# A change to a kernel

A Trainium2 kernel in Tile for eight cores. Each change is traced through the code before it is run; then its result is given, and at the end why.

## The inputs

From the reference program:

~~~python
kernel_name = 'mk_adaln_d1_jaxref_r4_8b40f5'
~~~

The reference program's inputs, by name, type and shape, before any split over the cores:

~~~text
L0_attn_x: bfloat16 [4, 1024, 256]
L0_attn_Wq: bfloat16 [256, 256]
L0_attn_bq: bfloat16 [256]
L0_attn_Wk: bfloat16 [256, 256]
L0_attn_bk: bfloat16 [256]
L0_attn_Wv: bfloat16 [256, 256]
L0_attn_bv: bfloat16 [256]
L0_ffn_gate_w: bfloat16 [256, 8]
L0_ffn_dense_1_w: bfloat16 [8, 1024, 256]
L0_ffn_dense_1_b: bfloat16 [8, 1024]
L0_ffn_dense_2_w: bfloat16 [8, 256, 512]
L0_ffn_dense_2_b: bfloat16 [8, 256]
L0_c: bfloat16 [4, 256]
L0_wmod: bfloat16 [256, 1536]
~~~

## The kernel

This version passes the check below.

~~~python
import numpy as np
import ml_dtypes
from concourse import mybir
import concourse.bass as bass
from concourse.libnrt import ArmIdentity, PhysicalAddress, get_dma_mask_from_physical
BF = mybir.dt.bfloat16
F32 = mybir.dt.float32
F16 = mybir.dt.float16
U16 = mybir.dt.uint16
U32 = mybir.dt.uint32
I32 = mybir.dt.int32
A = mybir.ActivationFunctionType
OP = mybir.AluOpType
AX = mybir.AxisListType
C = 168
NS = 8 * C
GROUPS = [[0, 1, 2, 3, 4], [5, 6, 7]]
CORES = [list(range(8))]
def input_shard_spec():
    return {
        "L0_attn_x": (("core_a", "core_b"), "hbm", None),
        "L0_c": (("core_a", "core_b"), None),
        "L0_ffn_dense_1_w": ("core_a", ("core_b", "hbm"), None),
        "L0_ffn_dense_2_w": ("core_a", None, ("core_b", "hbm")),
    }
def _bf_consts():
    e = np.arange(256)
    f = np.arange(129)
    ang = 2 * np.pi * np.outer(e, f) / 256.0
    Fm = np.zeros((256, 260))
    Fm[:, 0:129] = np.cos(ang)
    Fm[:, 129] = np.cos(ang[:, 1])
    Fm[:, 130:259] = -np.sin(ang)
    Fm[:, 130] = 0.0
    Fm[:, 258] = 0.0
    Fm[:, 259] = -np.sin(ang[:, 1])
    d = np.arange(256)
    IA = 2 * np.cos(2 * np.pi * np.outer(np.arange(128), d) / 256.0)
    IA[0] = 1.0
    IB = -2 * np.sin(2 * np.pi * np.outer(np.arange(128), d) / 256.0)
    IB[0] = (-1.0) ** d
    IF = np.stack([IA, IB]) / 256.0
    p = np.arange(128)
    tri = (p[:, None] <= p[None, :]).astype(float)
    tris = (p[:, None] < p[None, :]).astype(float)
    io = np.tile(1.0 + np.arange(C)[None, :], (128, 1))
    rest = np.concatenate([np.eye(128), tri, tris, IF.transpose(1, 0, 2).reshape(128, 512), io], axis=1)
    return (Fm.reshape(2, 128, 260).transpose(1, 0, 2).reshape(128, 520).astype(ml_dtypes.bfloat16),
            rest.astype(ml_dtypes.bfloat16))
def _h_consts():
    p = np.arange(128)
    b16 = (p[:, None] % 16 == p[None, :] % 16).astype(float)
    oj = (p[:, None] // 16 == np.arange(8)[None, :]).astype(float)
    return np.concatenate([b16, oj], axis=1).astype(np.float16)
def _f_consts():
    io8 = np.arange(8)
    ce = np.zeros((2, 8))
    inn = np.zeros((2, 8))
    zz = np.zeros((2, 8))
    for g, es in enumerate(GROUPS):
        for i, e in enumerate(es):
            ce[g, e] = i * C - len(es) * C
            inn[g, e] = 1.0
        zz[g] = len(es) * C
    row = np.concatenate([io8, ce.reshape(-1), inn.reshape(-1), zz.reshape(-1)])
    return np.tile(row[None, :], (128, 1)).astype(np.float32)
def _pm_consts():
    t = np.zeros((8, 8, 128))
    for r in range(8):
        if r % 2 == 1:
            t[r, r - 1, :] = 1.0
    return t.reshape(64, 128).astype(ml_dtypes.bfloat16)
def _route(arm):
    base = int(arm) // 8 * 8
    phys = {ArmIdentity(base + j, n=256).logical % 8: (base + j) % 128 for j in range(8)}
    rank = arm.logical % 8
    dst = PhysicalAddress.from_phys(phys[0], node_id=arm.node_id_4)
    if rank == 0:
        return rank, dst, [bin(get_dma_mask_from_physical(phys[r], phys[0])).count("1") for r in range(1, 8)]
    return rank, dst, get_dma_mask_from_physical(phys[rank], phys[0])
def kernel(tc, ins, outs):
    nc = tc.nc
    x = ins["L0_attn_x"]
    with (
        tc.sbuf_pool(name="const", bufs=1) as cp,
        tc.sbuf_pool(name="work", bufs=2) as wp,
        tc.psum_pool(name="ps", bufs=1) as ps,
    ):
        nbuf = {"A": 4, "B": 2, "C": 2}
        def bank(shape, dt=F32, tag="A"):
            n = int(np.prod(shape[1:]))
            t = ps.tile([128, 512 if dt == F32 else 1024], dt, name="bank" + tag, tag="bank" + tag, bufs=nbuf[tag])
            v = t[:shape[0], :n]
            if len(shape) == 3:
                v = v.rearrange("p (a b) -> p a b", a=shape[1])
            return v
        nc.scalar.preload_act_table_set("natural_log_exp_and_others")
        pid = nc.sync.partition_id()
        c0, c1 = _bf_consts()
        xt = cp.tile([128, 4, 256], BF, name="xt")
        nc.sync.dma_start(out=xt[:], in_=x[0].rearrange("(t p) d -> p t d", p=128))
        cF = cp.tile([128, 520], BF, name="cF")
        nc.scalar.dma_start(out=cF[:], in_=nc.inline_tensor(c0, name="cFd")[:])
        wq = cp.tile([128, 3, 2, 256], BF, name="wq")
        for i, n in enumerate(["Wq", "Wk", "Wv"]):
            (nc.sync, nc.scalar, nc.sync)[i].dma_start(out=wq[:, i], in_=ins["L0_attn_" + n][:, :].rearrange("(k p) d -> p k d", p=128))
        rows = cp.tile([44, 256], BF, name="rows")
        for i, n in enumerate(["bq", "bk", "bv"]):
            nc.scalar.dma_start(out=rows[i:i + 1, :], in_=ins["L0_attn_" + n][None, :])
        nc.scalar.dma_start(out=rows[3:4, :], in_=ins["L0_c"][:, :])
        cb = cp.tile([128, 384 + 512 + C], BF, name="cb")
        nc.sync.dma_start(out=cb[:], in_=nc.inline_tensor(c1, name="cbd")[:])
        wm = cp.tile([128, 2, 1536], BF, name="wm")
        wmv = ins["L0_wmod"][:, :].rearrange("(k p) m -> p k m", p=128)
        nc.sync.dma_start(out=wm[:, :, 0:512], in_=wmv[:, :, 0:512])
        nc.scalar.dma_start(out=rows[4:12, :], in_=ins["L0_ffn_dense_2_b"][:, :])
        nc.scalar.dma_start(out=rows[12:44, :], in_=ins["L0_ffn_dense_1_b"][:, :].rearrange("e (j c) -> (e j) c", c=256))
        w1 = cp.tile([128, 4, 2, 256], BF, name="w1")
        nc.sync.dma_start(out=w1[:], in_=ins["L0_ffn_dense_1_w"][:, :, :].rearrange("e (f g) d -> f e g d", g=2))
        w2 = cp.tile([128, 4, 2, 128], BF, name="w2")
        nc.sync.dma_start(out=w2[:], in_=ins["L0_ffn_dense_2_w"][:, :, :].rearrange("e (t p) f -> p e t f", p=128))
        nc.sync.dma_start(out=wm[:, :, 512:1536], in_=wmv[:, :, 512:1536])
        gw = cp.tile([128, 2, 8], BF, name="gw")
        nc.scalar.dma_start(out=gw[:], in_=ins["L0_ffn_gate_w"][:, :].rearrange("(t p) e -> p t e", p=128))
        hc = cp.tile([128, 136], F16, name="hc")
        nc.scalar.dma_start(out=hc[:], in_=nc.inline_tensor(_h_consts(), name="hcd")[:])
        fc = cp.tile([128, 56], F32, name="fc")
        nc.scalar.dma_start(out=fc[:], in_=nc.inline_tensor(_f_consts(), name="fcd")[:])
        pm = cp.tile([8, 128], BF, name="pm")
        pmd = nc.inline_tensor(_pm_consts(), name="pmd")
        nc.sync.dma_start(out=pm[:], in_=pmd[bass.ds(pid * 8, 8), :])
        Fm = cF[:].rearrange("p (k f) -> p k f", k=2)
        ident = cb[:, 0:128]
        tri = cb[:, 128:256]
        tris = cb[:, 256:384]
        IFc = cb[:, 384:896].rearrange("p (k f) -> p k f", k=2)
        iota1 = cb[:, 896:896 + C]
        b16 = hc[:, 0:128]
        oj = hc[:, 128:136]
        io8 = fc[:, 0:8]
        ceg = fc[:, 8:24].rearrange("p (g e) -> p g e", g=2)
        ing = fc[:, 24:40].rearrange("p (g e) -> p g e", g=2)
        zg = fc[:, 40:56].rearrange("p (g e) -> p g e", g=2)
        ones = cp.tile([128, 128], BF, name="ones")
        nc.vector.memset(ones[:], 1.0)
        eps5 = cp.tile([128, 1], F32, name="eps5")
        nc.vector.memset(eps5[:], 1e-5)
        eps8 = cp.tile([128, 1], F32, name="eps8")
        nc.vector.memset(eps8[:], 1e-8)
        tiny = cp.tile([128, 1], F32, name="tiny")
        nc.vector.memset(tiny[:], 1e-19)
        st1 = cp.tile([128, 4, 6], F32, name="st1")
        mv1 = cp.tile([128, 4, 2], F32, name="mv1")
        for t in range(4):
            nc.vector.bn_stats(out=st1[:, t], in_=xt[:, t])
        for t in range(4):
            nc.vector.bn_aggr(out=mv1[:, t], in_=st1[:, t])
        def rstd_of(mv, n, nm):
            l = wp.tile([128, n], F32, name="lnv" + nm)
            r = cp.tile([128, n], F32, name="rstd" + nm)
            nc.scalar.activation(l[:], mv, A.Ln, bias=eps5[:])
            nc.scalar.activation(r[:], l[:], A.Exp, scale=-0.5)
            return r
        rp = bank([128, 24], BF, tag="C")
        for k in range(2):
            nc.tensor.transpose(rp[:, 12 * k:12 * k + 12], rows[0:12, 128 * k:128 * k + 128], ident[0:12, 0:12])
        rT = cp.tile([128, 2, 12], BF, name="rT")
        nc.vector.tensor_copy(out=rT[:], in_=rp.rearrange("p (k a) -> p k a", k=2))
        rp2 = bank([128, 2, 44], BF, tag="C")
        for g in range(2):
            nc.tensor.transpose(rp2[:, g], rows[0:44, g:256:2], ident[0:44, 0:44])
        b1c = cp.tile([128, 2, 32], F32, name="b1c")
        nc.vector.tensor_copy(out=b1c[:], in_=rp2[:, :, 12:44])
        b1v = cp.tile([128, 32], F32, name="b1v")
        nc.vector.tensor_scalar(out=b1v[:], in0=b1c[:, 1], scalar1=1.0, scalar2=None, op0=OP.add)
        sc = cp.tile([128, 2], BF, name="sc")
        scn = cp.tile([128, 2], F32, name="scn")
        sce = cp.tile([128, 2], F32, name="sce")
        nc.vector.tensor_scalar(out=scn[:], in0=rT[:, :, 3], scalar1=-1.0, scalar2=80.0, op0=OP.mult, op1=OP.min)
        nc.scalar.activation(sce[:], scn[:], A.Exp)
        nc.vector.tensor_scalar(out=sce[:], in0=sce[:], scalar1=1.0, scalar2=None, op0=OP.add)
        nc.vector.reciprocal(out=scn[:], in_=sce[:])
        nc.vector.tensor_tensor(out=sc[:], in0=scn[:], in1=rT[:, :, 3], op=OP.mult)
        rstd1 = rstd_of(mv1[:, :, 1], 4, "a")
        xn = cp.tile([128, 4, 256], BF, name="xn")
        for t in range(4):
            nc.vector.tensor_scalar(out=xn[:, t], in0=xt[:, t], scalar1=mv1[:, t, 0:1], scalar2=rstd1[:, t:t + 1],
                                    op0=OP.subtract, op1=OP.mult)
        Aw = cp.tile([128, 3, 2, 260], BF, name="Aw")
        for j in range(3):
            for dt in range(2):
                pa = bank([128, 260])
                for k in range(2):
                    nc.tensor.matmul(pa, lhsT=wq[:, j, k, 128 * dt:128 * dt + 128], rhs=Fm[:, k], start=k == 0, stop=k == 1)
                if (j + dt) % 2:
                    nc.scalar.copy(Aw[:, j, dt], pa)
                else:
                    nc.vector.tensor_copy(out=Aw[:, j, dt], in_=pa)
        brow = cp.tile([1, 3, 260], BF, name="brow")
        for j in range(3):
            pb = bank([1, 260], tag="C")
            for k in range(2):
                nc.tensor.matmul(pb, lhsT=rT[:, k, j:j + 1], rhs=Fm[:, k], start=k == 0, stop=k == 1)
            nc.scalar.copy(brow[:, j], pb)
        def modcols(chunks, nm):
            pmn = bank([128, 2 * len(chunks)], tag="B")
            for i, ch in enumerate(chunks):
                for dt in range(2):
                    for k in range(2):
                        nc.tensor.matmul(pmn[:, 2 * i + dt:2 * i + dt + 1],
                                         lhsT=wm[:, k, 256 * ch + 128 * dt:256 * ch + 128 * dt + 128],
                                         rhs=sc[:, k:k + 1], start=k == 0, stop=k == 1)
            m = cp.tile([128, len(chunks), 2], F32, name="mod" + nm)
            nc.vector.tensor_copy(out=m[:], in_=pmn.rearrange("p (a b) -> p a b", b=2))
            return m
        m1 = modcols([0, 1], "a")
        ca1 = cp.tile([128, 2], F32, name="ca1")
        nc.vector.tensor_scalar(out=ca1[:], in0=m1[:, 1], scalar1=1.0, scalar2=None, op0=OP.add)
        hT = cp.tile([128, 2, 512], BF, name="hT")
        pt = bank([128, 2, 512], BF, tag="B")
        for t in range(4):
            for dt in range(2):
                nc.tensor.transpose(pt[:, dt, 128 * t:128 * t + 128], xn[:, t, 128 * dt:128 * dt + 128], ident)
        nc.vector.tensor_scalar(out=hT[:, 0], in0=pt[:, 0], scalar1=ca1[:, 0:1], scalar2=m1[:, 0, 0:1], op0=OP.mult, op1=OP.add)
        nc.scalar.activation(hT[:, 1], pt[:, 1], A.Identity, bias=m1[:, 0, 1:2], scale=ca1[:, 1:2])
        wsend = cp.tile([128, 4, 768], BF, name="wsend")
        wr = cp.tile([128, 4, 8, 768], BF, name="wr")
        def wtrans(i):
            pw = bank([128, 768], BF, tag="C")
            for dt in range(2):
                for g in range(2):
                    o = (dt * 2 + g) * 128
                    nc.tensor.transpose(pw[:, o:o + 128], w1[:, i, g, 128 * dt:128 * dt + 128], ident)
            for t in range(2):
                nc.tensor.transpose(pw[:, 512 + 128 * t:640 + 128 * t], w2[:, i, t], ident)
            nc.vector.tensor_copy(out=wsend[:, i, 0:512], in_=pw[:, 0:512])
            nc.scalar.mul(wsend[:, i, 512:768], pw[:, 512:768], 1.0 / 1.702)
        for i in range(4):
            wtrans(i)
        def wgather(i):
            with tc.collective(replica_groups=CORES, shared_outs=[wr[:, i]], sems=1) as cc:
                (recv,) = cc.sems
                inc = cc.remote_dma_broadcast_einops(wr[:, i], wsend[:, i], remote_sem=recv, repeat="R p f -> S p R f")
                cc.wait_inc(recv, inc, acquire=[wr[:, i]])
        wgather(0)
        qh = cp.tile([128, 4, 2, 130], BF, name="qh")
        X = cp.tile([128, 4, 2, 130], BF, name="X")
        for t in range(4):
            z = wp.tile([128, 3, 260], BF, name="z")
            for j in range(3):
                pz = bank([128, 260])
                for dt in range(2):
                    nc.tensor.matmul(pz, lhsT=hT[:, dt, 128 * t:128 * t + 128], rhs=Aw[:, j, dt], start=dt == 0, stop=False)
                nc.tensor.matmul(pz, lhsT=ones[0:1, :], rhs=brow[0:1, j], start=False, stop=True)
                nc.scalar.copy(z[:, j], pz)
            sq = wp.tile([128, 3, 260], BF, name="sq")
            nc.vector.tensor_tensor(out=sq[:], in0=z[:], in1=z[:], op=OP.mult)
            m2 = wp.tile([128, 3, 130], BF, name="m2")
            nc.vector.tensor_tensor(out=m2[:], in0=sq[:, :, 0:130], in1=sq[:, :, 130:260], op=OP.add)
            lm = wp.tile([128, 3, 130], F32, name="lm")
            nc.scalar.activation(lm[:], m2[:], A.Ln, bias=tiny[:])
            mg = wp.tile([128, 3, 130], F32, name="mg")
            nc.scalar.activation(mg[:], lm[:], A.Exp, scale=0.5)
            u = wp.tile([128, 3, 130], F32, name="u")
            nc.scalar.activation(u[:], mg[:], A.Ln, bias=eps8[:])
            nc.vector.tensor_tensor(out=u[:, 1], in0=u[:, 1], in1=u[:, 2], op=OP.add)
            r = wp.tile([128, 2, 130], BF, name="r")
            nc.scalar.activation(r[:], u[:, 0:2], A.Exp, scale=-1.0)
            zz = z[:].rearrange("p j (h f) -> p j h f", h=2)
            nc.vector.tensor_tensor(out=qh[:, t], in0=zz[:, 0], in1=r[:, 0:1].broadcast_to([128, 2, 130]), op=OP.mult)
            kn = wp.tile([128, 2, 130], BF, name="kn")
            nc.vector.tensor_tensor(out=kn[:], in0=zz[:, 1], in1=r[:, 1:2].broadcast_to([128, 2, 130]), op=OP.mult)
            t1 = wp.tile([128, 2, 130], BF, name="t1")
            t2 = wp.tile([128, 2, 130], BF, name="t2")
            nc.vector.tensor_tensor(out=t1[:], in0=kn[:], in1=zz[:, 2, 0:1].broadcast_to([128, 2, 130]), op=OP.mult)
            nc.vector.tensor_tensor(out=t2[:], in0=kn[:], in1=zz[:, 2, 1:2].broadcast_to([128, 2, 130]), op=OP.mult)
            nc.vector.tensor_tensor(out=X[:, t, 0], in0=t1[:, 0], in1=t2[:, 1], op=OP.subtract)
            nc.vector.tensor_tensor(out=X[:, t, 1], in0=t1[:, 1], in1=t2[:, 0], op=OP.add)
        Xf = X[:].rearrange("p t h f -> p t (h f)")
        pe = bank([1, 260], tag="B")
        for t in range(4):
            nc.tensor.matmul(pe, lhsT=ones[:, 0:1], rhs=Xf[:, t], start=t == 0, stop=t == 3)
        ex = cp.tile([1, 2, 260], BF, name="ex")
        nc.vector.tensor_copy(out=ex[:, 0], in_=pe)
        nc.vector.tensor_tensor(out=ex[:, 1], in0=pe, in1=ex[:, 0], op=OP.subtract)
        exr = cp.tile([8, 520], BF, name="exr")
        with tc.collective(replica_groups=CORES, shared_outs=[exr[:]], sems=1) as cc:
            (recv,) = cc.sems
            inc = cc.remote_dma_broadcast_einops(exr[:], ex[:].rearrange("p a f -> p (a f)"), remote_sem=recv,
                                                 repeat="R p f -> S (R p) f")
            cc.wait_inc(recv, inc, acquire=[exr[:]])
        for i in range(1, 4):
            wgather(i)
        m2c = modcols([3, 4, 5], "b")
        cb1 = cp.tile([128, 2], F32, name="cb1")
        nc.vector.tensor_scalar(out=cb1[:], in0=m2c[:, 1], scalar1=1.0, scalar2=None, op0=OP.add)
        def gclamp(out, g, shape, nm):
            s = cp.tile(shape, F32, name="gs" + nm)
            a = cp.tile(shape, F32, name="ga" + nm)
            nc.vector.tensor_scalar(out=s[:], in0=g, scalar1=0.0, scalar2=2.0, op0=OP.is_ge, op1=OP.mult)
            nc.vector.scalar_tensor_tensor(out=a[:], in0=s[:], scalar=-1.0, in1=g, op0=OP.add, op1=OP.mult)
            nc.vector.tensor_scalar(out=a[:], in0=a[:], scalar1=0.25, scalar2=None, op0=OP.max)
            nc.vector.scalar_tensor_tensor(out=out, in0=s[:], scalar=-1.0, in1=a[:], op0=OP.add, op1=OP.mult)
        gbc = cp.tile([128, 2], F32, name="gbc")
        gclamp(gbc[:], m2c[:, 2], [128, 2], "b")
        b2c = cp.tile([128, 2, 8], F32, name="b2c")
        nc.vector.tensor_copy(out=b2c[:], in_=rT[:, :, 4:12])
        pga = bank([128, 256], tag="B")
        for k in range(2):
            nc.tensor.matmul(pga, lhsT=sc[:, k:k + 1].broadcast_to([128, 128]), rhs=wm[:, k, 512:768], start=k == 0, stop=k == 1)
        gar = cp.tile([128, 256], F32, name="gar")
        gclamp(gar[:], pga, [128, 256], "a")
        IFg = cp.tile([128, 2, 256], BF, name="IFg")
        for k in range(2):
            nc.vector.tensor_tensor(out=IFg[:, k], in0=IFc[:, k], in1=gar[:], op=OP.mult)
        x2 = cp.tile([128, 4, 256], F32, name="x2")
        xn2 = cp.tile([128, 4, 256], BF, name="xn2")
        oh = cp.tile([128, 2, 4, 8], F32, name="oh")
        mk = cp.tile([128, 4, 8], BF, name="mk")
        v8 = cp.tile([128, 4, 8], F32, name="v8")
        i8 = cp.tile([128, 4, 8], U32, name="i8")
        pos = cp.tile([128, 4, 8], F32, name="pos")
        D = cp.tile([128, 4, 8, C], BF, name="D")
        for t in range(4):
            S = bank([128, 260])
            nc.tensor.matmul(S, lhsT=tri, rhs=Xf[:, t], start=True, stop=False)
            for tt in range(t):
                nc.tensor.matmul(S, lhsT=ones[:], rhs=Xf[:, tt], start=False, stop=False)
            nc.tensor.matmul(S, lhsT=pm[:], rhs=exr[:, 0:260], start=False, stop=False)
            nc.tensor.matmul(S, lhsT=pm[:], rhs=exr[:, 260:520], start=False, stop=True)
            sb = wp.tile([128, 2, 130], BF, name="sb")
            nc.scalar.copy(sb[:], S.rearrange("p (h f) -> p h f", h=2))
            t1 = wp.tile([128, 2, 130], BF, name="t1")
            t2 = wp.tile([128, 2, 130], BF, name="t2")
            nc.vector.tensor_tensor(out=t1[:], in0=sb[:], in1=qh[:, t, 0:1].broadcast_to([128, 2, 130]), op=OP.mult)
            nc.vector.tensor_tensor(out=t2[:], in0=sb[:], in1=qh[:, t, 1:2].broadcast_to([128, 2, 130]), op=OP.mult)
            Y = wp.tile([128, 2, 130], BF, name="Y")
            nc.vector.tensor_tensor(out=Y[:, 0], in0=t1[:, 0], in1=t2[:, 1], op=OP.add)
            nc.vector.tensor_tensor(out=Y[:, 1], in0=t1[:, 1], in1=t2[:, 0], op=OP.subtract)
            nc.vector.tensor_copy(out=Y[:, 1, 0:1], in_=Y[:, 0, 128:129])
            py = bank([128, 2, 128], BF, tag="C")
            for k in range(2):
                nc.tensor.transpose(py[:, k], Y[:, k, 0:128], ident)
            YT = wp.tile([128, 2, 128], BF, name="YT")
            nc.scalar.copy(YT[:], py)
            po = bank([128, 256], tag="B")
            nc.tensor.matmul(po, lhsT=ident, rhs=xt[:, t], start=True, stop=False)
            for k in range(2):
                nc.tensor.matmul(po, lhsT=YT[:, k], rhs=IFg[:, k], start=False, stop=k == 1)
            st2 = wp.tile([128, 6], F32, name="st2")
            nc.vector.bn_stats(out=st2[:], in_=po)
            mv2 = wp.tile([128, 2], F32, name="mv2")
            nc.vector.bn_aggr(out=mv2[:], in_=st2[:])
            nc.scalar.copy(x2[:, t], po)
            r2 = rstd_of(mv2[:, 1:2], 1, "b%d" % t)
            nc.vector.tensor_scalar(out=xn2[:, t], in0=po, scalar1=mv2[:, 0:1], scalar2=r2[:], op0=OP.subtract, op1=OP.mult)
            ph = bank([128, 2, 128], BF, tag="C")
            for k in range(2):
                nc.tensor.transpose(ph[:, k], xn2[:, t, 128 * k:128 * k + 128], ident)
            h2T = wp.tile([128, 2, 128], BF, name="h2T")
            nc.vector.tensor_scalar(out=h2T[:, 0], in0=ph[:, 0], scalar1=cb1[:, 0:1], scalar2=m2c[:, 0, 0:1], op0=OP.mult, op1=OP.add)
            nc.scalar.activation(h2T[:, 1], ph[:, 1], A.Identity, bias=m2c[:, 0, 1:2], scale=cb1[:, 1:2])
            pg = bank([128, 8])
            for k in range(2):
                nc.tensor.matmul(pg, lhsT=h2T[:, k], rhs=gw[:, k], start=k == 0, stop=k == 1)
            gts = wp.tile([128, 8], F32, name="gts")
            nc.vector.tensor_copy(out=gts[:], in_=pg)
            nc.vector.max_with_indices(out_max=v8[:, t], out_indices=i8[:, t], in_=gts[:])
            idf = wp.tile([128, 2], F32, name="idf")
            nc.vector.tensor_copy(out=idf[:], in_=i8[:, t, 0:2])
            for k in range(2):
                nc.vector.tensor_scalar(out=oh[:, k, t], in0=io8, scalar1=idf[:, k:k + 1], scalar2=None, op0=OP.is_equal)
            nc.vector.tensor_tensor(out=mk[:, t], in0=oh[:, 0, t], in1=oh[:, 1, t], op=OP.add)
            pp = bank([128, 8])
            nc.tensor.matmul(pp, lhsT=tris, rhs=mk[:, t], start=True, stop=t == 0)
            for tt in range(t):
                nc.tensor.matmul(pp, lhsT=ones[:], rhs=mk[:, tt], start=False, stop=tt == t - 1)
            pq = wp.tile([128, 8], BF, name="pq")
            nc.vector.scalar_tensor_tensor(out=pq[:], in0=pp, scalar=1.0, in1=mk[:, t], op0=OP.add, op1=OP.mult)
            nc.scalar.copy(pos[:, t], pp)
            nc.vector.tensor_tensor(out=D[:, t], in0=iota1[:, None, :].broadcast_to([128, 8, C]),
                                    in1=pq[:, :, None].broadcast_to([128, 8, C]), op=OP.is_equal)
        wk = cp.tile([128, 2, 4], F32, name="wk")
        dv = cp.tile([128, 4], F32, name="dv")
        nc.vector.tensor_tensor(out=dv[:], in0=v8[:, :, 1], in1=v8[:, :, 0], op=OP.subtract)
        ed = cp.tile([128, 4], F32, name="ed")
        nc.scalar.activation(ed[:], dv[:], A.Exp)
        nc.vector.tensor_scalar(out=dv[:], in0=ed[:], scalar1=1.0, scalar2=None, op0=OP.add)
        nc.vector.reciprocal(out=wk[:, 0], in_=dv[:])
        nc.vector.tensor_tensor(out=wk[:, 1], in0=wk[:, 0], in1=ed[:], op=OP.mult)
        ok = cp.tile([128, 4, 8], F32, name="ok")
        nc.gpsimd.tensor_scalar(out=ok[:], in0=pos[:], scalar1=float(C), scalar2=None, op0=OP.is_lt)
        s4 = [128, 4, 8]
        sl = cp.tile([128, 2, 2, 4], F32, name="sl")
        for g in range(2):
            va = cp.tile(s4, F32, name="va%d" % g)
            vb = cp.tile(s4, F32, name="vb%d" % g)
            nc.gpsimd.tensor_tensor(out=va[:], in0=pos[:], in1=ceg[:, g, None, :].broadcast_to(s4), op=OP.add)
            nc.gpsimd.tensor_tensor(out=vb[:], in0=ok[:], in1=ing[:, g, None, :].broadcast_to(s4), op=OP.mult)
            nc.gpsimd.tensor_tensor(out=va[:], in0=va[:], in1=vb[:], op=OP.mult)
            tm = cp.tile([128, 2, 4, 8], F32, name="tm%d" % g)
            for k in range(2):
                nc.gpsimd.tensor_tensor(out=tm[:, k], in0=va[:], in1=oh[:, k], op=OP.mult)
            nc.vector.tensor_reduce(out=sl[:, g], in_=tm[:], axis=AX.X, op=OP.add)
        slf = cp.tile([128, 2, 8], F32, name="slf")
        nc.gpsimd.tensor_tensor(out=slf[:], in0=sl[:].rearrange("p g k t -> p g (k t)"), in1=zg, op=OP.add)
        W = cp.tile([128, 16, 8], F16, name="W")
        nc.gpsimd.tensor_tensor(out=W[:], in0=oj[:, None, :].broadcast_to([128, 16, 8]),
                                in1=slf[:].rearrange("p g a -> p (g a)")[:, :, None].broadcast_to([128, 16, 8]), op=OP.mult)
        pc = bank([128, 128], tag="B")
        nc.tensor.matmul(pc, lhsT=b16, rhs=W[:].rearrange("p a b -> p (a b)"), start=True, stop=True)
        idC = cp.tile([128, 2, 2, 32], U16, name="idC")
        nc.vector.tensor_scalar(out=idC[:], in0=pc.rearrange("p (g k a) -> p g k a", g=2, k=2), scalar1=2.0, scalar2=None, op0=OP.mult)
        hg = cp.tile([128, 2, NS], BF, name="hg")
        ys = []
        for g, es in enumerate(GROUPS):
            y = cp.tile([128, len(es) * C + 8, 2], BF, name="y%d" % g)
            nc.gpsimd.memset(y[:, len(es) * C:], 0.0)
            ys.append(y)
        b2g = cp.tile([128, 2, 8], F32, name="b2g")
        for k in range(2):
            nc.vector.tensor_scalar(out=b2g[:, k], in0=b2c[:, k], scalar1=gbc[:, k:k + 1], scalar2=None, op0=OP.mult)
        def disp(e0, e1):
            n = (e1 - e0) * C
            pd = [bank([128, n], tag="C") for _ in range(2)]
            for dt in range(2):
                for t in range(4):
                    nc.tensor.matmul(pd[dt], lhsT=xn2[:, t, 128 * dt:128 * dt + 128], rhs=D[:, t, e0:e1].rearrange("p e c -> p (e c)"),
                                     start=t == 0, stop=t == 3)
            nc.vector.tensor_scalar(out=hg[:, 0, C * e0:C * e1], in0=pd[0], scalar1=cb1[:, 0:1], scalar2=m2c[:, 0, 0:1], op0=OP.mult, op1=OP.add)
            nc.scalar.activation(hg[:, 1, C * e0:C * e1], pd[1], A.Identity, bias=m2c[:, 0, 1:2], scale=cb1[:, 1:2])
        hhs = {}
        def up(e):
            i, a = e % 4, e // 4
            gsb = wp.tile([128, 4, C], BF, name="gsb")
            vsb = wp.tile([128, 4, C], BF, name="vsb")
            for jp in range(2):
                pg = bank([128, 2, C])
                pv = bank([128, 2, C])
                for g, pb in ((0, pg), (1, pv)):
                    for jj in range(2):
                        j = 2 * jp + jj
                        for dt in range(2):
                            o = (dt * 2 + g) * 128
                            nc.tensor.matmul(pb[:, jj], lhsT=wr[:, i, 4 * a + j, o:o + 128], rhs=hg[:, dt, C * e:C * e + C], start=dt == 0, stop=dt == 1)
                for jj in range(2):
                    j = 2 * jp + jj
                    nc.scalar.activation(gsb[:, j], pg[:, jj], A.Identity, bias=b1c[:, 0, 4 * e + j:4 * e + j + 1])
                    nc.vector.tensor_scalar(out=vsb[:, j], in0=pv[:, jj], scalar1=b1v[:, 4 * e + j:4 * e + j + 1], scalar2=10.0,
                                            op0=OP.add, op1=OP.min)
            nc.vector.tensor_scalar(out=gsb[:], in0=gsb[:], scalar1=9.0, scalar2=None, op0=OP.min)
            ssb = wp.tile([128, 4, C], BF, name="ssb")
            nc.scalar.activation(ssb[:], gsb[:], A.Silu, scale=1.702)
            hh = wp.tile([128, 4, C], BF, name="hh")
            nc.vector.scalar_tensor_tensor(out=hh[:], in0=vsb[:], scalar=-8.0, in1=ssb[:], op0=OP.max, op1=OP.mult)
            hhs[e] = hh
        def down(e):
            i, a = e % 4, e // 4
            hh = hhs.pop(e)
            g = 0 if e in GROUPS[0] else 1
            o = GROUPS[g].index(e) * C
            py = bank([128, 2, C], tag="B")
            for dt in range(2):
                for j in range(4):
                    nc.tensor.matmul(py[:, dt], lhsT=wr[:, i, 4 * a + j, 512 + 128 * dt:640 + 128 * dt], rhs=hh[:, j], start=j == 0, stop=j == 3)
            nc.scalar.activation(ys[g][:, o:o + C, 0], py[:, 0], A.Identity, bias=b2g[:, 0, e:e + 1], scale=gbc[:, 0:1])
            nc.vector.tensor_scalar(out=ys[g][:, o:o + C, 1], in0=py[:, 1], scalar1=gbc[:, 1:2], scalar2=b2g[:, 1, e:e + 1], op0=OP.mult, op1=OP.add)
        gk = [[None, None], [None, None]]
        def gather(g):
            for k in range(2):
                gt = cp.tile([128, 512, 2], BF, name="gk%d%d" % (g, k))
                nc.gpsimd.indirect_copy(gt[:], ys[g][:], idC[:, g, k], i_know_this_is_slow=True)
                gk[g][k] = gt
        with tc.manual_schedule(engines={mybir.EngineType.PE}):
            disp(0, 1)
            up(0)
            disp(1, 4)
            for e in range(1, 8):
                up(e)
                if e == 2:
                    disp(4, 7)
                if e == 5:
                    disp(7, 8)
                down(e - 1)
                if e - 1 == GROUPS[0][-1]:
                    gather(0)
            down(7)
            gather(1)
        ot = cp.tile([128, 4, 256], BF, name="ot")
        for t in range(4):
            pk = bank([128, 2, 256])
            for k in range(2):
                for dt in range(2):
                    for g in range(2):
                        nc.tensor.matmul(pk[:, k, 128 * dt:128 * dt + 128], lhsT=gk[g][k][:, 128 * t:128 * t + 128, dt], rhs=ident,
                                         start=g == 0, stop=g == 1)
            nc.vector.scalar_tensor_tensor(out=x2[:, t], in0=pk[:, 0], scalar=wk[:, 0, t:t + 1], in1=x2[:, t], op0=OP.mult, op1=OP.add)
            nc.vector.scalar_tensor_tensor(out=ot[:, t], in0=pk[:, 1], scalar=wk[:, 1, t:t + 1], in1=x2[:, t], op0=OP.mult, op1=OP.add)
        og = cp.tile([128, 4, 8, 256], BF, name="og")
        ov = outs[0][:, :, :].rearrange("b (h t p) d -> p t (b h) d", p=128, t=4)
        with tc.collective(replica_groups=CORES, shared_outs=[og[:]], sems=4) as cc:
            for arm in tc.SwitchCoreId([mybir.EngineType.Pool, mybir.EngineType.SP], n=256):
                rank, dst, masks = _route(arm)
                if rank == 0:
                    cc.wait_entry_barrier(synchronizes=[og[:]])
                for t in range(4):
                    if rank == 0:
                        cc.wait_inc(cc.sems[t], sum(masks), acquire=[og[:, t]])
                        nc.sync.dma_start(out=ov[:, t, 0], in_=ot[:, t])
                        nc.sync.dma_start(out=ov[:, t, 1:8], in_=og[:, t, 1:8])
                    else:
                        cc.remote_dma(og[:, t, rank], ot[:, t], remote_sem=cc.sems[t], pid=dst.pnc, routing_id=dst.rid,
                                      dma_engine_mask=masks)
~~~

## The check

Each version is built for the chip and then run in the instruction-level simulator with its race detector on. The run must end, and the outputs must be finite and agree with the reference within bounds. A version can fail by a data race, a semaphore race, a deadlock, NaN or inf, wrong values, a read of memory that it has not written, or a refusal by the build. The simulator fills memory that was never written with NaN and refuses most reads of bytes that still belong to an earlier tile. Tile gives a tile its slot at its first write; tiles of one tag take their slots in the order in which the code first writes them, while other ready work may be reordered; a deadlock over slots is found when the kernel is built.

## Change 1, to the kernel above

~~~diff
--- before.py
+++ after.py
@@ -43,7 +43,7 @@
     p = np.arange(128)
     tri = (p[:, None] <= p[None, :]).astype(float)
     tris = (p[:, None] < p[None, :]).astype(float)
-    io = np.tile(1.0 + np.arange(C)[None, :], (128, 1))
+    io = np.tile(1.0 + np.repeat(np.arange(C), 8)[None, :], (128, 1))
     rest = np.concatenate([np.eye(128), tri, tris, IF.transpose(1, 0, 2).reshape(128, 512), io], axis=1)
     return (Fm.reshape(2, 128, 260).transpose(1, 0, 2).reshape(128, 520).astype(ml_dtypes.bfloat16),
             rest.astype(ml_dtypes.bfloat16))
@@ -86,10 +86,9 @@
         tc.sbuf_pool(name="work", bufs=2) as wp,
         tc.psum_pool(name="ps", bufs=1) as ps,
     ):
-        nbuf = {"A": 4, "B": 2, "C": 2}
-        def bank(shape, dt=F32, tag="A"):
+        def bank(shape, tag, dt=F32):
             n = int(np.prod(shape[1:]))
-            t = ps.tile([128, 512 if dt == F32 else 1024], dt, name="bank" + tag, tag="bank" + tag, bufs=nbuf[tag])
+            t = ps.tile([128, 512 if dt == F32 else 1024], dt, name="bank%d" % tag, tag="bank%d" % tag)
             v = t[:shape[0], :n]
             if len(shape) == 3:
                 v = v.rearrange("p (a b) -> p a b", a=shape[1])
@@ -108,7 +107,7 @@
         for i, n in enumerate(["bq", "bk", "bv"]):
             nc.scalar.dma_start(out=rows[i:i + 1, :], in_=ins["L0_attn_" + n][None, :])
         nc.scalar.dma_start(out=rows[3:4, :], in_=ins["L0_c"][:, :])
-        cb = cp.tile([128, 384 + 512 + C], BF, name="cb")
+        cb = cp.tile([128, 384 + 512 + 8 * C], BF, name="cb")
         nc.sync.dma_start(out=cb[:], in_=nc.inline_tensor(c1, name="cbd")[:])
         wm = cp.tile([128, 2, 1536], BF, name="wm")
         wmv = ins["L0_wmod"][:, :].rearrange("(k p) m -> p k m", p=128)
@@ -134,7 +133,7 @@
         tri = cb[:, 128:256]
         tris = cb[:, 256:384]
         IFc = cb[:, 384:896].rearrange("p (k f) -> p k f", k=2)
-        iota1 = cb[:, 896:896 + C]
+        iota1 = cb[:, 896:896 + 8 * C].rearrange("p (c e) -> p c e", e=8)
         b16 = hc[:, 0:128]
         oj = hc[:, 128:136]
         io8 = fc[:, 0:8]
@@ -161,12 +160,12 @@
             nc.scalar.activation(l[:], mv, A.Ln, bias=eps5[:])
             nc.scalar.activation(r[:], l[:], A.Exp, scale=-0.5)
             return r
-        rp = bank([128, 24], BF, tag="C")
+        rp = bank([128, 24], 6, BF)
         for k in range(2):
             nc.tensor.transpose(rp[:, 12 * k:12 * k + 12], rows[0:12, 128 * k:128 * k + 128], ident[0:12, 0:12])
         rT = cp.tile([128, 2, 12], BF, name="rT")
         nc.vector.tensor_copy(out=rT[:], in_=rp.rearrange("p (k a) -> p k a", k=2))
-        rp2 = bank([128, 2, 44], BF, tag="C")
+        rp2 = bank([128, 2, 44], 7, BF)
         for g in range(2):
             nc.tensor.transpose(rp2[:, g], rows[0:44, g:256:2], ident[0:44, 0:44])
         b1c = cp.tile([128, 2, 32], F32, name="b1c")
@@ -189,7 +188,7 @@
         Aw = cp.tile([128, 3, 2, 260], BF, name="Aw")
         for j in range(3):
             for dt in range(2):
-                pa = bank([128, 260])
+                pa = bank([128, 260], (2 * j + dt) % 4)
                 for k in range(2):
                     nc.tensor.matmul(pa, lhsT=wq[:, j, k, 128 * dt:128 * dt + 128], rhs=Fm[:, k], start=k == 0, stop=k == 1)
                 if (j + dt) % 2:
@@ -198,12 +197,12 @@
                     nc.vector.tensor_copy(out=Aw[:, j, dt], in_=pa)
         brow = cp.tile([1, 3, 260], BF, name="brow")
         for j in range(3):
-            pb = bank([1, 260], tag="C")
+            pb = bank([1, 260], 4 + j % 2)
             for k in range(2):
                 nc.tensor.matmul(pb, lhsT=rT[:, k, j:j + 1], rhs=Fm[:, k], start=k == 0, stop=k == 1)
             nc.scalar.copy(brow[:, j], pb)
         def modcols(chunks, nm):
-            pmn = bank([128, 2 * len(chunks)], tag="B")
+            pmn = bank([128, 2 * len(chunks)], 7)
             for i, ch in enumerate(chunks):
                 for dt in range(2):
                     for k in range(2):
@@ -217,7 +216,7 @@
         ca1 = cp.tile([128, 2], F32, name="ca1")
         nc.vector.tensor_scalar(out=ca1[:], in0=m1[:, 1], scalar1=1.0, scalar2=None, op0=OP.add)
         hT = cp.tile([128, 2, 512], BF, name="hT")
-        pt = bank([128, 2, 512], BF, tag="B")
+        pt = bank([128, 2, 512], 6, BF)
         for t in range(4):
             for dt in range(2):
                 nc.tensor.transpose(pt[:, dt, 128 * t:128 * t + 128], xn[:, t, 128 * dt:128 * dt + 128], ident)
@@ -226,7 +225,7 @@
         wsend = cp.tile([128, 4, 768], BF, name="wsend")
         wr = cp.tile([128, 4, 8, 768], BF, name="wr")
         def wtrans(i):
-            pw = bank([128, 768], BF, tag="C")
+            pw = bank([128, 768], 4 + i % 2, BF)
             for dt in range(2):
                 for g in range(2):
                     o = (dt * 2 + g) * 128
@@ -248,7 +247,7 @@
         for t in range(4):
             z = wp.tile([128, 3, 260], BF, name="z")
             for j in range(3):
-                pz = bank([128, 260])
+                pz = bank([128, 260], (3 * t + j) % 4)
                 for dt in range(2):
                     nc.tensor.matmul(pz, lhsT=hT[:, dt, 128 * t:128 * t + 128], rhs=Aw[:, j, dt], start=dt == 0, stop=False)
                 nc.tensor.matmul(pz, lhsT=ones[0:1, :], rhs=brow[0:1, j], start=False, stop=True)
@@ -277,7 +276,7 @@
             nc.vector.tensor_tensor(out=X[:, t, 0], in0=t1[:, 0], in1=t2[:, 1], op=OP.subtract)
             nc.vector.tensor_tensor(out=X[:, t, 1], in0=t1[:, 1], in1=t2[:, 0], op=OP.add)
         Xf = X[:].rearrange("p t h f -> p t (h f)")
-        pe = bank([1, 260], tag="B")
+        pe = bank([1, 260], 4)
         for t in range(4):
             nc.tensor.matmul(pe, lhsT=ones[:, 0:1], rhs=Xf[:, t], start=t == 0, stop=t == 3)
         ex = cp.tile([1, 2, 260], BF, name="ex")
@@ -305,7 +304,7 @@
         gclamp(gbc[:], m2c[:, 2], [128, 2], "b")
         b2c = cp.tile([128, 2, 8], F32, name="b2c")
         nc.vector.tensor_copy(out=b2c[:], in_=rT[:, :, 4:12])
-        pga = bank([128, 256], tag="B")
+        pga = bank([128, 256], 5)
         for k in range(2):
             nc.tensor.matmul(pga, lhsT=sc[:, k:k + 1].broadcast_to([128, 128]), rhs=wm[:, k, 512:768], start=k == 0, stop=k == 1)
         gar = cp.tile([128, 256], F32, name="gar")
@@ -320,9 +319,9 @@
         v8 = cp.tile([128, 4, 8], F32, name="v8")
         i8 = cp.tile([128, 4, 8], U32, name="i8")
         pos = cp.tile([128, 4, 8], F32, name="pos")
-        D = cp.tile([128, 4, 8, C], BF, name="D")
-        for t in range(4):
-            S = bank([128, 260])
+        D = cp.tile([128, 4, C, 8], BF, name="D")
+        for t in range(4):
+            S = bank([128, 260], t % 2)
             nc.tensor.matmul(S, lhsT=tri, rhs=Xf[:, t], start=True, stop=False)
             for tt in range(t):
                 nc.tensor.matmul(S, lhsT=ones[:], rhs=Xf[:, tt], start=False, stop=False)
@@ -338,12 +337,12 @@
             nc.vector.tensor_tensor(out=Y[:, 0], in0=t1[:, 0], in1=t2[:, 1], op=OP.add)
             nc.vector.tensor_tensor(out=Y[:, 1], in0=t1[:, 1], in1=t2[:, 0], op=OP.subtract)
             nc.vector.tensor_copy(out=Y[:, 1, 0:1], in_=Y[:, 0, 128:129])
-            py = bank([128, 2, 128], BF, tag="C")
+            py = bank([128, 2, 128], 4, BF)
             for k in range(2):
                 nc.tensor.transpose(py[:, k], Y[:, k, 0:128], ident)
             YT = wp.tile([128, 2, 128], BF, name="YT")
             nc.scalar.copy(YT[:], py)
-            po = bank([128, 256], tag="B")
+            po = bank([128, 256], 2 + t % 2)
             nc.tensor.matmul(po, lhsT=ident, rhs=xt[:, t], start=True, stop=False)
             for k in range(2):
                 nc.tensor.matmul(po, lhsT=YT[:, k], rhs=IFg[:, k], start=False, stop=k == 1)
@@ -354,13 +353,13 @@
             nc.scalar.copy(x2[:, t], po)
             r2 = rstd_of(mv2[:, 1:2], 1, "b%d" % t)
             nc.vector.tensor_scalar(out=xn2[:, t], in0=po, scalar1=mv2[:, 0:1], scalar2=r2[:], op0=OP.subtract, op1=OP.mult)
-            ph = bank([128, 2, 128], BF, tag="C")
+            ph = bank([128, 2, 128], 5, BF)
             for k in range(2):
                 nc.tensor.transpose(ph[:, k], xn2[:, t, 128 * k:128 * k + 128], ident)
             h2T = wp.tile([128, 2, 128], BF, name="h2T")
             nc.vector.tensor_scalar(out=h2T[:, 0], in0=ph[:, 0], scalar1=cb1[:, 0:1], scalar2=m2c[:, 0, 0:1], op0=OP.mult, op1=OP.add)
             nc.scalar.activation(h2T[:, 1], ph[:, 1], A.Identity, bias=m2c[:, 0, 1:2], scale=cb1[:, 1:2])
-            pg = bank([128, 8])
+            pg = bank([128, 8], 6)
             for k in range(2):
                 nc.tensor.matmul(pg, lhsT=h2T[:, k], rhs=gw[:, k], start=k == 0, stop=k == 1)
             gts = wp.tile([128, 8], F32, name="gts")
@@ -371,15 +370,15 @@
             for k in range(2):
                 nc.vector.tensor_scalar(out=oh[:, k, t], in0=io8, scalar1=idf[:, k:k + 1], scalar2=None, op0=OP.is_equal)
             nc.vector.tensor_tensor(out=mk[:, t], in0=oh[:, 0, t], in1=oh[:, 1, t], op=OP.add)
-            pp = bank([128, 8])
+            pp = bank([128, 8], 7)
             nc.tensor.matmul(pp, lhsT=tris, rhs=mk[:, t], start=True, stop=t == 0)
             for tt in range(t):
                 nc.tensor.matmul(pp, lhsT=ones[:], rhs=mk[:, tt], start=False, stop=tt == t - 1)
             pq = wp.tile([128, 8], BF, name="pq")
             nc.vector.scalar_tensor_tensor(out=pq[:], in0=pp, scalar=1.0, in1=mk[:, t], op0=OP.add, op1=OP.mult)
             nc.scalar.copy(pos[:, t], pp)
-            nc.vector.tensor_tensor(out=D[:, t], in0=iota1[:, None, :].broadcast_to([128, 8, C]),
-                                    in1=pq[:, :, None].broadcast_to([128, 8, C]), op=OP.is_equal)
+            nc.vector.tensor_tensor(out=D[:, t], in0=iota1,
+                                    in1=pq[:, None, :].broadcast_to([128, C, 8]), op=OP.is_equal)
         wk = cp.tile([128, 2, 4], F32, name="wk")
         dv = cp.tile([128, 4], F32, name="dv")
         nc.vector.tensor_tensor(out=dv[:], in0=v8[:, :, 1], in1=v8[:, :, 0], op=OP.subtract)
@@ -407,7 +406,7 @@
         W = cp.tile([128, 16, 8], F16, name="W")
         nc.gpsimd.tensor_tensor(out=W[:], in0=oj[:, None, :].broadcast_to([128, 16, 8]),
                                 in1=slf[:].rearrange("p g a -> p (g a)")[:, :, None].broadcast_to([128, 16, 8]), op=OP.mult)
-        pc = bank([128, 128], tag="B")
+        pc = bank([128, 128], 4)
         nc.tensor.matmul(pc, lhsT=b16, rhs=W[:].rearrange("p a b -> p (a b)"), start=True, stop=True)
         idC = cp.tile([128, 2, 2, 32], U16, name="idC")
         nc.vector.tensor_scalar(out=idC[:], in0=pc.rearrange("p (g k a) -> p g k a", g=2, k=2), scalar1=2.0, scalar2=None, op0=OP.mult)
@@ -422,10 +421,10 @@
             nc.vector.tensor_scalar(out=b2g[:, k], in0=b2c[:, k], scalar1=gbc[:, k:k + 1], scalar2=None, op0=OP.mult)
         def disp(e0, e1):
             n = (e1 - e0) * C
-            pd = [bank([128, n], tag="C") for _ in range(2)]
+            pd = [bank([128, n], 6 + q) for q in range(2)]
             for dt in range(2):
                 for t in range(4):
-                    nc.tensor.matmul(pd[dt], lhsT=xn2[:, t, 128 * dt:128 * dt + 128], rhs=D[:, t, e0:e1].rearrange("p e c -> p (e c)"),
+                    nc.tensor.matmul(pd[dt], lhsT=xn2[:, t, 128 * dt:128 * dt + 128], rhs=D[:, t, :, e0:e1].transpose([0, 2, 1]),
                                      start=t == 0, stop=t == 3)
             nc.vector.tensor_scalar(out=hg[:, 0, C * e0:C * e1], in0=pd[0], scalar1=cb1[:, 0:1], scalar2=m2c[:, 0, 0:1], op0=OP.mult, op1=OP.add)
             nc.scalar.activation(hg[:, 1, C * e0:C * e1], pd[1], A.Identity, bias=m2c[:, 0, 1:2], scale=cb1[:, 1:2])
@@ -435,8 +434,8 @@
             gsb = wp.tile([128, 4, C], BF, name="gsb")
             vsb = wp.tile([128, 4, C], BF, name="vsb")
             for jp in range(2):
-                pg = bank([128, 2, C])
-                pv = bank([128, 2, C])
+                pg = bank([128, 2, C], 2 * jp)
+                pv = bank([128, 2, C], 2 * jp + 1)
                 for g, pb in ((0, pg), (1, pv)):
                     for jj in range(2):
                         j = 2 * jp + jj
@@ -452,14 +451,14 @@
             ssb = wp.tile([128, 4, C], BF, name="ssb")
             nc.scalar.activation(ssb[:], gsb[:], A.Silu, scale=1.702)
             hh = wp.tile([128, 4, C], BF, name="hh")
-            nc.vector.scalar_tensor_tensor(out=hh[:], in0=vsb[:], scalar=-8.0, in1=ssb[:], op0=OP.max, op1=OP.mult)
+            (nc.gpsimd if e < 5 else nc.vector).scalar_tensor_tensor(out=hh[:], in0=vsb[:], scalar=-8.0, in1=ssb[:], op0=OP.max, op1=OP.mult)
             hhs[e] = hh
         def down(e):
             i, a = e % 4, e // 4
             hh = hhs.pop(e)
             g = 0 if e in GROUPS[0] else 1
             o = GROUPS[g].index(e) * C
-            py = bank([128, 2, C], tag="B")
+            py = bank([128, 2, C], 4 + e % 2)
             for dt in range(2):
                 for j in range(4):
                     nc.tensor.matmul(py[:, dt], lhsT=wr[:, i, 4 * a + j, 512 + 128 * dt:640 + 128 * dt], rhs=hh[:, j], start=j == 0, stop=j == 3)
@@ -488,7 +487,7 @@
             gather(1)
         ot = cp.tile([128, 4, 256], BF, name="ot")
         for t in range(4):
-            pk = bank([128, 2, 256])
+            pk = bank([128, 2, 256], t)
             for k in range(2):
                 for dt in range(2):
                     for g in range(2):
~~~

### Trace

1. Hunks in order.
 - `io` becomes `np.repeat(np.arange(C), 8)`, so constant `c1` gets wider.
 - `bank` loses `nbuf` and takes an integer tag. Tags 0 to 7 have the pool's `bufs=1`.
 - `cb` is widened to `384 + 512 + 8 * C`, and `iota1` becomes a 3-D view.
 - `rp` 6, `rp2` 7, `pa` (2j+dt)%4, `pb` 4+j%2, `pmn` 7, `pt` 6, `pw` 4+i%2, `pz` (3t+j)%4, `pe` 4, `pga` 5.
 - `D` becomes `[128, 4, C, 8]`. `S` t%2, `py` 4, `po` 2+t%2, `ph` 5, `pg` 6, `pp` 7. The compare that writes `D` is rewritten.
 - `pc` 4. `pd` 6 and 7, with a transposed `rhs`. In `up`, `pg`/`pv` take 2jp and 2jp+1. `hh` moves to GpSimd for e < 5. In `down`, `py` takes 4+e%2. `pk` takes t.

2. Constant width. `rest` has 128+128+128+512+1344 = 2240 columns, and `cb` has 384+512+1344 = 2240. The DMA shapes agree. `iota1 = cb[:, 896:896 + 8 * C].rearrange("p (c e) -> p c e", e=8)` reads column 896+8c+e, which `np.repeat` fills with c+1. First: c=0, e=0..7 gives 1. Middle: c=83 gives 84. Last: c=167 gives 168, which bf16 holds exactly, being below 256.

3. Is `D` still the same one-hot? `pq` is (position+1)·mask for expert e. `pq[:, None, :].broadcast_to([128, C, 8])` varies over e alone, `iota1` over c alone. So `D[p,t,c,e]` is 1 exactly where position equals c and e is chosen. Masked experts have pq = 0 and never match 1..168; overflowing positions exceed 168 and never match, since bf16 rounding above 256 cannot bring a value down to 168. Output `D[:, t]` is `[128, C, 8]`, matching both inputs. All three are in SBUF from partition 0, so the quadrant warning on two-input VectorE instructions does not arise.

4. The reader of `D`: `rhs=D[:, t, :, e0:e1].transpose([0, 2, 1])`. The slice is `[128, C, ne]` with steps 8 and 1; permuted it is `[128, ne, C]` with steps 1 and 8. Streaming order is therefore e outer, c inner: column (e−e0)·168+c, the order that `hg[:, 0, C * e0:C * e1]` expects. `disp(0,1)` gives 168 columns, `disp(1,4)` and `disp(4,7)` 504, `disp(7,8)` 168. All are at most 512, one bank. The partition axis stays first, as the Trainium skill's SBUF page requires of every compute operand.

5. Is a 3-D moving operand against the 2-D `pd` (`[128, n]`) accepted? Element counts are equal, and an operand is a start plus step/count pairs, so the engine can express it. The printed lines do not show whether the builder compares dimension lists, nor the `transpose` method of an access pattern. This stays a residual risk of a refusal, without evidence for one.

6. PSUM count: eight tags times one buffer times 2 KiB is 8 banks, exactly the capacity. A BF tile is 1024·2 = 2048 bytes, an F32 tile 512·4 = 2048, so each tag keeps one size. Every call passes shape, tag, dtype in the new order; `pd` uses `6 + q`, so its two live tiles differ.

7. Does any tag need a new tile while code later on still needs the old one? With one slot that could deadlock.
 - Tag 6: `rp` is read by the `rT` copy, then `pt` is written. `pt` is read into `hT`, then each `pg` is copied to `gts` at once, then `pd[0]`.
 - Tag 7: `rp2` is read into `b1c`, then `pmn` a, `pmn` b, the four `pp` (last read `nc.scalar.copy(pos[:, t], pp)`), then `pd[1]`.
 - Tags 4/5: `pb` 4,5,4; `pw` 4,5,4,5; `pe` 4, whose last read is the subtraction into `ex[:, 1]`; `pga` 5; then `py` 4 and `ph` 5 per t; `pc` 4.
 - Tags 0..3: `pa` 0,1,2,3,0,1; `pz` 0,1,2 / 3,0,1 / 2,3,0 / 1,2,3; `S` 0,1,0,1; `po` 2,3,2,3.
 Each tile's last reader is written before the next tile of its tag, so code order itself is a schedule that completes.

8. The manual PE block. `disp(0,1)` fills 6,7; `up(0)` fills 0,1 (jp=0) and 2,3 (jp=1); `disp(1,4)` takes 6,7 after `hg` is evacuated. `up(1)` takes 0,1 once `gsb`/`vsb` evacuation of `up(0)` ends; those readers need only `b1c` and `b1v`. `down(0)` takes 4, `down(1)` 5, `down(7)` 5.

9. Tag 4 question: `down(0)` must follow `pc`, whose matmul waits on GpSimd's `W`, while GpSimd now also runs `hh`. Could Pool wait on PE in a ring? `W` depends on `pos`, `oh` and `sl`, all from the routing loop and independent of the block. `hh` of e=0 needs only `up(0)`. If Pool runs it first, `up(0)` does not wait on `pc`. `pc` is read by the `idC` conversion, after which tag 4 is free. No ring.

10. `gather(0)` is written after `down(4)`, hence after `hh` for e=0..4 and 5, the latter on VectorE. Pool's copy needs `down(0..4)`, which need Pool's own earlier `hh`; those depend only on `up`. `hh` has two buffers: at e=2, `hh(2)` reuses the slot of `hh(0)`, released by `down(0)`, which comes before `up(2)` on PE. Forward only.

11. Is the GpSimd operand legal? `hh`, `vsb` and `ssb` are SBUF tiles, so the rule that GpSimd cannot touch PSUM holds. It reads only its own partitions. The Trainium skill does not say whether GpSimd has this fused two-operator form. The arithmetic is max then multiply, unchanged.

12. Bank sharing and accumulation. `modcols` still runs its groups one after another in one bank, and `up` does so for `jj`. Each k pair or dt run finishes before the next start, so a cleared bit harms no open group. Reuse between engines is ordered by the slot release. `pk` in bank t follows the last `up`.

13. Space: `cb` grows by 1176·2 = 2352 bytes. Large tiles (`wr` 49152, `og` 16384, `D` 10752 unchanged, others) sum near 154 KiB, with about 36 KiB of doubled work tiles, below 208 KiB.

14. Weighing. No ordering, value or slot fault was found. The riskiest new access is the permuted read of `D`, closed for value by `np.repeat(np.arange(C), 8)` and the e-outer column order of `hg`. What remains is builder acceptance of the 3-D moving operand and of the GpSimd form. The forecast is a pass; if it fails, a refusal by the build is the likeliest form.

Verdict before the run: it passes the check (chance of passing: 83 in 100).

### Result

The version was refused by the build.

~~~text
ValueError: I-850: Engine Pool is invalid for TensorScalarPtr instruction. Must be DVE. A scalar_tensor_tensor runs only on the Vector engine (DVE), and the compiler refuses the program. Use nc.vector.scalar_tensor_tensor
~~~

## Trying a fix

Step 11 left open whether GpSimd has the fused form, and step 14 kept it as a residual risk. The message settles it: Pool is invalid for TensorScalarPtr, because `scalar_tensor_tensor` runs only on DVE. The line of the change at fault is `(nc.gpsimd if e < 5 else nc.vector).scalar_tensor_tensor(...)` in `up`, reached first by `up(0)` and then by e = 1 to 4. Every other printed `scalar_tensor_tensor` is issued from `nc.vector`, so the slip occurs once. A repair that keeps this work on GpSimd has to compute max(vsb, -8)·ssb there for e < 5 with forms Pool accepts. The kernel already issues `nc.gpsimd.tensor_scalar` with one operator and `nc.gpsimd.tensor_tensor` with `OP.mult`. Splitting the product into those two keeps the work on GpSimd, whereas sending it all to VectorE would undo that part of the change.

~~~diff
--- before.py
+++ after.py
@@ -452,5 +452,9 @@
             nc.scalar.activation(ssb[:], gsb[:], A.Silu, scale=1.702)
             hh = wp.tile([128, 4, C], BF, name="hh")
-            (nc.gpsimd if e < 5 else nc.vector).scalar_tensor_tensor(out=hh[:], in0=vsb[:], scalar=-8.0, in1=ssb[:], op0=OP.max, op1=OP.mult)
+            if e < 5:
+                nc.gpsimd.tensor_scalar(out=vsb[:], in0=vsb[:], scalar1=-8.0, scalar2=None, op0=OP.max)
+                nc.gpsimd.tensor_tensor(out=hh[:], in0=vsb[:], in1=ssb[:], op=OP.mult)
+            else:
+                nc.vector.scalar_tensor_tensor(out=hh[:], in0=vsb[:], scalar=-8.0, in1=ssb[:], op0=OP.max, op1=OP.mult)
             hhs[e] = hh
         def down(e):
~~~

The patched lines leave no fused form on Pool. The clamp in place on `vsb` is exact, since -8 and every `vsb` value are bf16, and its only later reader is the multiply. No tile or space is added, and the slot order is unchanged. The first refusal may have hidden another fault: the permuted `rhs` of `disp`, or a deadlock over the one-buffer banks. Steps 3, 4 and 7 argue against those, so a pass is likely. Chance of passing: 87 in 100.

The patched version passed the check.

The run confirms that Pool accepts the two one-operator forms and that the check passes with them; the patched version was not run on a chip. The patch cures the fault. The work of `hh` for e < 5 stays on GpSimd, as the change wanted, and what is given up is the single fused instruction: there are now two on Pool, the first of which rewrites `vsb` in place. No other printed place needs mending.

## Why change 1 failed

The deciding rule comes from the build's message: the fused two-operator instruction exists on the Vector engine alone, wherever its operands lie. Before the change the call in `up` stood on `nc.vector` for all eight experts, and that engine choice was what protected it.

On a chip. The build refuses this version, so no program exists and nothing reaches a chip.

The trace in hindsight. Step 11 went wrong. It tested memory and partitions, raised the question whether GpSimd has the fused form, and moved on to "The arithmetic is max then multiply, unchanged." Operand legality was taken as enough, and whether the engine has the instruction was never settled. Step 14 still counted it as residual and named a build refusal as the likeliest failure, but forecast a pass.

The printed code held a hint, not a proof: `gclamp`, `pq` and the output loop all keep their fused calls on `nc.vector`, while `nc.gpsimd` does only `tensor_scalar`, `tensor_tensor`, `memset` and `indirect_copy`. The moved call was thus the only fused form on Pool.

Step 5's other doubt, the permuted `D` operand, is settled: the patched version keeps it and passes. Step 9 is loose on one point: `pos` and `oh` come from the loop over `t`, while `sl` is reduced after that loop. It is still independent of the PE block, so the step's conclusion stands.

To carry over. When a change moves an instruction to another engine, check that the engine has that instruction as well as that its operands are reachable; by this build's message a `scalar_tensor_tensor` runs only on the Vector engine, even with all operands in SBUF.
